# Graph convolution, expert mixtures and attention over 3327 token rows

A Trainium2 kernel in raw Bass, and a series of changes to it. Each change is traced through the code, then its result is given.

Tokens are held as 26 tiles of 128 rows, and the phases (graph layers, expert mixtures, attention) run as blocks in which each engine has its own instruction stream. In `expert_layers` each chunk of 256 routed rows is loaded with its expert's weights into one of two buffers. The rows are transposed on the tensor engine, and operands are split into a high and a low part by the scalar and vector engines so that three matmuls stand for one product. In `attend` the scalar engine exponentiates score tiles into a ring of `probs` slots, and the denominators are summed by the Pool, vector and tensor engines. Within a block the engines are ordered by counting semaphores, several of them seeded with `sem_inc` so that the first passes find their buffers free.

## The inputs

The reference program's inputs, by name, type and shape:

~~~text
x: float32 [3327, 256]
adj: float32 [3327, 3327]
L0_gnn_W: float32 [256, 256]
L0_gnn_b: float32 [256]
L0_ffn_gate_w: float32 [256, 8]
L0_ffn_gate_b: float32 [8]
L0_ffn_w1: float32 [8, 256, 1024]
L0_ffn_b1: float32 [8, 1024]
L0_ffn_w2: float32 [8, 1024, 256]
L0_ffn_b2: float32 [8, 256]
L1_gnn_W: float32 [256, 256]
L1_gnn_b: float32 [256]
L1_ffn_ln1_g: float32 [256]
L1_ffn_ln1_b: float32 [256]
L1_ffn_ln2_g: float32 [256]
L1_ffn_ln2_b: float32 [256]
L1_ffn_wq: float32 [256, 256]
L1_ffn_bq: float32 [256]
L1_ffn_wk: float32 [256, 256]
L1_ffn_bk: float32 [256]
L1_ffn_wv: float32 [256, 256]
L1_ffn_bv: float32 [256]
L1_ffn_wo: float32 [256, 256]
L1_ffn_bo: float32 [256]
L1_ffn_router_w: float32 [256, 8]
L1_ffn_router_b: float32 [8]
L1_ffn_w1: float32 [8, 256, 1024]
L1_ffn_b1: float32 [8, 1024]
L1_ffn_w2: float32 [8, 1024, 256]
L1_ffn_b2: float32 [8, 256]
~~~

## The kernel

This version passes the check below. Parts that the changes do not touch are left out, as marked.

~~~python
import numpy as np
from contextlib import ExitStack
import concourse.bass as bass
from concourse import mybir
F32 = mybir.dt.float32
F32R = mybir.dt.float32r
BF16 = mybir.dt.bfloat16
I32 = mybir.dt.int32
ALU = mybir.AluOpType
ACT = mybir.ActivationFunctionType
AX = mybir.AxisListType
ds = bass.ds
TOKENS, D, HID, EXPERTS, HEADS = 3327, 256, 1024, 8, 8
P = 128
DK = D // HEADS
NT = -(-TOKENS // P)
NP = NT * P
KT = D // P
HT = HID // P
LAST = TOKENS - (NT - 1) * P
CHUNK = 256
NCH = NP // CHUNK
HALF = NT // 2
TOP_K = 2
CAPACITY = int(np.ceil(TOKENS * 1.6 / EXPERTS))
HG = HEADS // 4
ZERO_COLS = 4096
LN_EPS, GNN_EPS = 1e-5, 1e-8
N_ROWS, N_COLS = 6, 8
# ... lines 30 to 34 left out
NAMES = []
def named(name):
    NAMES.append(name)
    return f"{name}_{len(NAMES)}"
class Count:
    def __init__(self, sem):
        self.sem, self.value = sem, 0
    def inc(self, ins):
        ins.then_inc(self.sem, 1)
        self.value += 1
    def settle(self, eng):
        eng.wait_ge(self.sem, self.value)
def constants(nc, m, t, s):
    made, loaded = s("made"), s("params_loaded")
# ... lines 49 to 52 left out
    with nc.sbuf_tensor(named("adj_rows"), [P, 2, NP], F32) as adj_rows, \
            nc.sbuf_tensor(named("zeros"), [P, ZERO_COLS], F32) as zeros, \
            nc.sbuf_tensor(named("iota_i"), [P, 64], I32) as iota_i, \
# ... lines 56 to 80 left out
        def _(act):
            for dst, src in ((m.wg0, t["W0"]), (m.wg1, t["W1"]), (m.gate, t["gate"]), (m.router, t["router"]),
                             (m.rows, t["rows"]), (m.cols, t["cols"]), (m.bias8, t["bias8"])):
                act.dma_start(dst[:], src).then_inc(loaded, 16)
            act.wait_ge(zero_made, 1)
            for slots, rows in ((m.slots0, MOE0_CHUNKS * 2), (m.slots1, MOE1_CHUNKS * 2)):
                view = slots[0:rows * P, :].rearrange("(p n) d -> p (n d)", n=rows)
                for n in range(0, rows * D, ZERO_COLS):
                    w = min(ZERO_COLS, rows * D - n)
                    act.dma_start(view[:, n:n + w], zeros[:, 0:w]).then_inc(zero_done, 16)
                    zero_dmas.append(n)
            act.wait_ge(loaded, 16 * 7)
            act.wait_ge(zero_done, 16 * len(zero_dmas))
        @block.sync
        def _(sp):
            sp.dma_start(m.x[:], t["x"]).then_inc(x_loaded, 16)
            with sp.Fori(0, NT // 2) as i:
                for k in range(2):
                    sp.wait_ge(rows_summed, i * 2 + k + 1)
                    sp.dma_start(adj_rows[:, k, :], t["adj"][ds(i * 2 * P + k * P, P), :]).then_inc(rows_loaded[k], 16)
            sp.wait_ge(x_loaded, 16)
        @block.vector
        def _(dve):
            dve.sem_inc(rows_summed, 2)
            dve.memset(zeros[:], 0.0).then_inc(zero_made, 1)
            with dve.Fori(0, NT // 2) as i:
                for k in range(2):
                    dve.wait_ge(rows_loaded[k], i * 16 + 16)
                    dve.tensor_reduce(m.deg[:, ds(i * 2 + k, 1)], adj_rows[:, k, :], AX.X, ALU.add)\
                       .then_inc(rows_summed, 1)
            dve.wait_ge(rows_summed, NT + 2)
# ... lines 112 to 120 left out
def inverse_roots(nc, m, s):
    guard, rooted = s("guarded"), s("rooted")
    with nc.sbuf_tensor(named("deg_tmp"), [P, 4, NT], F32) as tmp, nc.Block() as block:
        @block.vector
        def _(dve):
            c = Count(guard)
            c.inc(dve.tensor_scalar(tmp[:, 0, :], m.deg[:], GNN_EPS, None, ALU.add))
            c.inc(dve.tensor_scalar(tmp[:, 1, :], m.deg[:], 1e-34, None, ALU.max))
            c.inc(dve.tensor_scalar(tmp[:, 2, :], m.deg[:], 0.0, None, ALU.is_gt))
            inverse_root(dve, c, rooted, 1, m.dis0[:], tmp[:, 0, :], tmp[:, 3, :])
            inverse_root(dve, c, rooted, 2, m.dis1[:], tmp[:, 1, :], tmp[:, 3, :])
            c.inc(dve.tensor_tensor(m.dis1[:], m.dis1[:], tmp[:, 2, :], ALU.mult))
            c.settle(dve)
        @block.scalar
        def _(act):
            act.wait_ge(guard, 2)
            act.activation(m.dis0[:], tmp[:, 0, :], ACT.Sqrt).then_inc(rooted, 1)
            act.activation(m.dis1[:], tmp[:, 1, :], ACT.Sqrt).then_inc(rooted, 1)
def normalise(nc, m, s, src, dst):
    stats, rooted, applied = s("stats"), s("var_rooted"), s("applied")
    with nc.sbuf_tensor(named("bn_st"), [P, NT, 6], F32) as st, nc.sbuf_tensor(named("bn_mv"), [P, NT, 2], F32) as mv, \
            nc.sbuf_tensor(named("bn_rs"), [P, NT], F32) as rs, nc.sbuf_tensor(named("bn_nb"), [P, NT], F32) as nb, \
            nc.sbuf_tensor(named("bn_vr"), [P, NT], F32) as vr, \
            nc.Block() as block:
        @block.vector
        def _(dve):
            c = Count(stats)
            for k in range(NT):
                c.inc(dve.bn_stats(st[:, k, :], src[:, k, :]))
            c.settle(dve)
            for k in range(NT):
                c.inc(dve.bn_aggr(mv[:, k, :], st[:, k, :]))
            c.settle(dve)
            c.inc(dve.tensor_scalar(vr[:], mv[:, :, 1], LN_EPS, None, ALU.add))
            inverse_root(dve, c, rooted, 1, rs[:], vr[:], nb[:])
            dve.scalar_tensor_tensor(nb[:], mv[:, :, 0], -1.0, rs[:], ALU.mult, ALU.mult).then_inc(applied, 1)
            with dve.Fori(0, NT // 2) as i:
                dve.tensor_scalar(dst[:, ds(i, 1), :], src[:, ds(i, 1), :],
                                  mv[:, ds(i, 1), 0:1].rearrange("p a b -> p (a b)"),
                                  rs[:, ds(i, 1)], ALU.subtract, ALU.mult)
            dve.drain()
        @block.scalar
        def _(act):
            act.wait_ge(stats, 2 * NT + 1)
            act.activation(rs[:], vr[:], ACT.Sqrt).then_inc(rooted, 1)
            act.wait_ge(applied, 1)
            with act.Fori(NT // 2, NT) as i:
                act.activation(dst[:, ds(i, 1), :], src[:, ds(i, 1), :], ACT.Identity,
                               bias=nb[:, ds(i, 1)], scale=rs[:, ds(i, 1)])
            act.drain()
def transposed_products(nc, m, s, src, products, take_act, take_dve, n_psum, affine=None, tail_sp=None):
    turned, copied, multiplied = s("turned"), s("copied"), s("multiplied")
    act_took, dve_took = s("act_took"), s("dve_took")
    with nc.sbuf_tensor(named("xt"), [P, 2, KT, P], F32) as xt, nc.psum_tensor(named("ps_turn"), [P, 2, 512], F32) as ps_turn, \
            nc.psum_tensor(named("ps_prod"), [P, 2, n_psum, 512], F32) as ps, nc.Block() as block:
        @block.tensor
        def _(pe):
            def turn(k):
                if k >= 2:
                    pe.wait_ge(copied, k - 1)
                for j in range(KT):
                    last = pe.transpose(ps_turn[:, k % 2, j * P:(j + 1) * P], src[:, k, j * P:(j + 1) * P], m.ident[:])
                last.then_inc(turned, 1)
            def multiply(k):
                pe.wait_ge(copied, k + 1)
                if k >= 2:
                    pe.wait_ge(act_took, k - 1)
                    pe.wait_ge(dve_took, k - 1)
                products(pe, xt[:, k % 2], ps[:, k % 2]).then_inc(multiplied, 1)
            turn(0)
            for k in range(NT):
                if k + 1 < NT:
                    turn(k + 1)
                multiply(k)
        @block.scalar
        def _(act):
            def copy(k):
# ... lines 198 to 204 left out
                if not affine:
                    last = act.activation(xt[:, k % 2].rearrange("p j n -> p (j n)"), ps_turn[:, k % 2, 0:D], ACT.Copy)
                last.then_inc(copied, 1)
            copy(0)
# ... lines 209 to 215 left out
        def _(dve):
            for k in range(NT):
                dve.wait_ge(multiplied, k + 1)
                take_dve(dve, k, ps[:, k % 2], act_took, dve_took)
            dve.wait_ge(dve_took, NT)
        if tail_sp:
            @block.sync
            def _(sp):
                tail_sp(sp, act_took, dve_took)
def graph_layer(nc, m, t, s, w, dis, bias, relu):
    with nc.sbuf_tensor(named("y_hi"), [P, NT, D], F32R) as y_hi, nc.sbuf_tensor(named("y_lo"), [P, NT, D], F32R) as y_lo:
# ... lines 227 to 230 left out
        def take_act(act, k, ps, took):
            act.activation(y_hi[:, k, :], ps[:, 0, 0:D], ACT.Copy, scale=dis[:, k:k + 1]).then_inc(took, 1)
        def take_dve(dve, k, ps, act_took, took):
            dve.wait_ge(act_took, k + 1)
            dve.scalar_tensor_tensor(y_lo[:, k, :], ps[:, 0, 0:D], dis[:, k:k + 1], y_hi[:, k, :].bitcast(F32),
                                     ALU.mult, ALU.subtract).then_inc(took, 1)
        transposed_products(nc, m, s, m.xhat, products, take_act, take_dve, 1)
        loaded = [s("adj_loaded0"), s("adj_loaded1")]
        hi_made, lo_made, used = s("hi_made"), s("lo_made"), s("halves_used")
        summed, taken, chain = s("chunk_summed"), s("chunk_taken"), s("taking")
        with nc.sbuf_tensor(named("adj_raw"), [P, 2, HALF * CHUNK], F32) as raw, \
                nc.sbuf_tensor(named("adj_hi"), [P, 2, HALF, CHUNK], F32R) as hi, \
                nc.sbuf_tensor(named("adj_lo"), [P, 2, HALF, CHUNK], F32R) as lo, \
                nc.sbuf_tensor(named("gnn_tmp"), [P, 2, D], F32) as tmp, \
                nc.psum_tensor(named("ps_gnn"), [P, 2, 512], F32) as ps, nc.Block() as block:
            @block.sync
            def _(sp):
                with sp.Fori(0, NCH) as c:
                    for k in range(2):
                        sp.wait_ge(lo_made, c * 2 + k + 1)
                        sp.dma_start(raw[:, k, :], t["adjT"][ds(c, 1), k].rearrange("a p n -> p (a n)")).then_inc(loaded[k], 16)
            @block.scalar
            def _(act):
                def split_hi(c, k):
                    act.wait_ge(loaded[k], c * 16 + 16)
                    if k == 0:
                        act.wait_ge(used, c + 1)
                    else:
                        act.wait_ge(summed, c * 2 + 2)
                    act.activation(hi[:, k].rearrange("p j n -> p (j n)"), raw[:, k, :], ACT.Copy).then_inc(hi_made, 1)
                with act.Fori(0, NCH) as c:
                    for k in range(2):
                        split_hi(c, k)
                act.wait_ge(hi_made, 2 * NCH)
            @block.tensor
            def _(pe):
                pe.sem_inc(used, 1)
                pe.sem_inc(summed, 2)
                with pe.Fori(0, NCH) as c:
                    for k in range(2):
                        pe.wait_ge(hi_made, c * 2 + k + 1)
                        pe.wait_ge(lo_made, c * 2 + k + 3)
                        for i in range(2):
                            if k == 0:
                                pe.wait_ge(taken, c * 2 + i + 1)
                            for j in range(HALF):
                                rows = slice(i * P, (i + 1) * P)
                                n = k * HALF + j
                                out = ps[:, i, 0:D]
# ... lines 280 to 287 left out
            def _(dve):
                dve.sem_inc(lo_made, 2)
                dve.sem_inc(taken, 2)
                def split_lo(c, k):
                    dve.wait_ge(hi_made, c * 2 + k + 1)
                    dve.tensor_tensor(lo[:, k].rearrange("p j n -> p (j n)"), raw[:, k, :],
                                      hi[:, k].rearrange("p j n -> p (j n)").bitcast(F32), ALU.subtract).then_inc(lo_made, 1)
                def take(c):
                    for i in range(2):
                        xs = m.x[:, ds(c * 2 + i, 1), :].rearrange("p a d -> p (a d)")
                        dve.wait_ge(summed, c * 2 + i + 3)
                        dve.scalar_tensor_tensor(tmp[:, i, :], ps[:, i, 0:D], dis[:, ds(c * 2 + i, 1)], bias,
                                                 ALU.mult, ALU.add).then_inc(taken, 1)
                        dve.wait_ge(taken, c * 2 + i + 3)
# ... lines 302 to 313 left out
def mixture_routes(nc, m, s, bias, top, capacity, chunks, slot_sets, weights):
    c_act, c_dve, c_pe = s("route_exp"), s("route_dve"), s("route_sums")
    with ExitStack() as ctx:
        def sb(name, shape, dt=F32):
            return ctx.enter_context(nc.sbuf_tensor(named("rt_" + name), shape, dt))
# ... lines 319 to 327 left out
        ps = ctx.enter_context(nc.psum_tensor(named("ps_rank"), [P, 2, 512], F32))
        block = ctx.enter_context(nc.Block())
        W = NT * EXPERTS
        rounds = 1 if capacity is None else 2
        def over_experts(a):
            return a.rearrange("p (t a) -> p t a", a=1).broadcast_to([P, NT, EXPERTS])
        def by_expert(a):
            return a.rearrange("p (a e) -> p a e", a=1).broadcast_to([P, NT, EXPERTS])
        @block.vector
        def _(dve):
# ... lines 338 to 343 left out
            do(dve.tensor_reduce(best[:], mask[:], AX.X, ALU.max))
            do(dve.tensor_tensor(key[:], mask[:], over_experts(best[:]), ALU.subtract))
            dve.wait_ge(c_act, 1)
            do(dve.tensor_reduce(total[:], prob[:], AX.X, ALU.add))
# ... lines 348 to 398 left out
            for n, (hot, (put, get)) in enumerate(zip(rows_of, slot_sets)):
                do(dve.tensor_tensor(key[:], hot[:], rank[:], ALU.mult))
                do(dve.tensor_reduce(best[:], key[:], AX.X, ALU.add))
                do(dve.scalar_tensor_tensor(total[:], m.token_f[:], float(chunks * CHUNK + n * NP), best[:],
                                            ALU.add, ALU.subtract))
                do(dve.tensor_tensor(total[:], total[:], fine[:], ALU.mult))
                do(dve.tensor_tensor(put[:], total[:], best[:], ALU.add))
                do(dve.tensor_scalar(get[:], best[:], float(chunks * CHUNK - 1), None, ALU.min))
        @block.scalar
        def _(act):
            act.wait_ge(c_dve, 3)
            act.activation(prob[:], key[:], ACT.Exp).then_inc(c_act, 1)
        @block.tensor
        def _(pe):
            for r in range(rounds):
                pe.wait_ge(c_dve, mask_at[r])
                flat = mask[:].rearrange("p t e -> p (t e)")
                pe.matmul(ps[:, 0, 0:W], m.before[:], flat, start=True, stop=True)
                pe.matmul(ps[:, 1, 0:W], m.ones[:], flat, start=True, stop=True).then_inc(c_pe, 1)
def mixture_scatter(nc, m, s, rows, slots, puts):
    sent = s("rows_sent")
    with nc.Block() as block:
        @block.gpsimd
        def _(pool):
            for put in puts:
                for k in range(NT):
                    pool.indirect_dma_start(out=slots, out_offset=bass.IndirectOffsetOnAxis(put[:, k:k + 1], 0),
                                            in_=rows[:, k, :], in_offset=None).then_inc(sent, 16)
            pool.wait_ge(sent, 16 * NT * len(puts))
def expert_layers(nc, m, t, s, layer, chunks, slots, results):
    loaded = [s("expert_loaded0"), s("expert_loaded1")]
    bias_loaded = [s("bias_loaded0"), s("bias_loaded1")]
    turned, rows_hi, rows_lo = s("ex_turned"), s("ex_rows_hi"), s("ex_rows_lo")
    weights_hi, weights_lo = s("ex_weights_hi"), s("ex_weights_lo")
    hidden_ps, gelu_made, hidden_hi, hidden_lo = s("ex_hidden_ps"), s("ex_gelu"), s("ex_hidden_hi"), s("ex_hidden_lo")
    out_ps, out_made = s("ex_out_ps"), s("ex_out_made")
    stored, res_free = [s("ex_stored0"), s("ex_stored1")], s("ex_res_free")
    w1_d, w2_d, b1_d, b2_d = (t[f"{n}_{layer}"] for n in ("w1", "w2", "b1", "b2"))
    TT = CHUNK // P
    W = KT * HID
    PAIRS = HT // 2
    with ExitStack() as ctx:
        def sb(name, shape, dt=F32):
            return ctx.enter_context(nc.sbuf_tensor(named("ex_" + name), shape, dt))
        w, w_hi, w_lo = sb("w", [P, 2, 2, W]), sb("w_hi", [P, 2, 2, W], F32R), sb("w_lo", [P, 2, 2, W], F32R)
        b1, b2 = sb("b1", [P, 2, HT]), sb("b2", [P, 2, D])
        rows = sb("rows", [P, 2, TT, D])
        rt_hi, rt_lo = sb("rt_hi", [P, KT, CHUNK], F32R), sb("rt_lo", [P, KT, CHUNK], F32R)
        hid, hid_hi, hid_lo = sb("hid", [P, HT, CHUNK]), sb("hid_hi", [P, HT, CHUNK], F32R), sb("hid_lo", [P, HT, CHUNK], F32R)
        res = sb("res", [P, 2, TT, D])
        ps_t = ctx.enter_context(nc.psum_tensor(named("ps_ex_t"), [P, KT, 512], F32))
        ps_h = ctx.enter_context(nc.psum_tensor(named("ps_ex_h"), [P, 4, 512], F32))
        ps_o = ctx.enter_context(nc.psum_tensor(named("ps_ex_o"), [P, TT, 512], F32))
        block = ctx.enter_context(nc.Block())
        def each_chunk(eng, one):
            with eng.Fori(0, chunks // 2 - 1) as i:
                one(i * 2, 0, True)
                one(i * 2 + 1, 1, True)
            one(chunks - 2, 0, True)
            one(chunks - 1, 1, False)
        @block.sync
        def _(sp):
            with sp.Fori(0, chunks // 2) as i:
                for k in range(2):
                    n = i * 2 + k
                    sp.wait_ge(weights_lo, n * 2 + 2)
                    e = sp.value_load(m.owner[0:1, ds(n, 1)], min_val=0, max_val=EXPERTS - 1)
                    sp.dma_start(rows[:, k], slots[ds(i * 2 * CHUNK + k * CHUNK, CHUNK), :].rearrange("(a p) d -> p a d", p=P)).then_inc(loaded[k], 16)
                    for dst, src in ((w[:, k, 0, :], w1_d), (w[:, k, 1, :], w2_d)):
                        sp.dma_start(dst, src[ds(e, 1)].rearrange("a p n -> (a p) n")).then_inc(loaded[k], 16)
                    sp.wait_ge(out_made, n + 1)
                    for dst, src in ((b1[:, k, :], b1_d), (b2[:, k, :], b2_d)):
                        sp.dma_start(dst, src[ds(e, 1)].rearrange("a p n -> (a p) n")).then_inc(bias_loaded[k], 16)
        def arrived(eng, n, k):
            eng.wait_ge(loaded[k], n * 24 + (48 - 24 * k))
        @block.tensor
        def _(pe):
            def turn(n, k):
                arrived(pe, n, k)
                for a in range(TT):
                    for j in range(KT):
                        last = pe.transpose(ps_t[:, j, a * P:(a + 1) * P], rows[:, k, a, j * P:(j + 1) * P], m.ident[:])
                last.then_inc(turned, 1)
            def three(out, hi, lo, by_hi, by_lo, start, stop):
                pe.matmul(out, hi, by_hi, start=start, stop=False)
                pe.matmul(out, hi, by_lo, start=False, stop=False)
                return pe.matmul(out, lo, by_hi, start=False, stop=stop)
            turn(0, 0)
            def one(n, k, has_next):
                pe.wait_ge(rows_lo, n + 1)
                pe.wait_ge(weights_lo, n * 2 + 5)
                for h in range(HT):
                    pe.wait_ge(gelu_made, n * HT + (h + 1))
                    for j in range(KT):
                        at = slice(j * HID + h * P, j * HID + (h + 1) * P)
                        last = three(ps_h[:, h % 4, 0:CHUNK], w_hi[:, k, 0, at], w_lo[:, k, 0, at],
                                     rt_hi[:, j, :], rt_lo[:, j, :], j == 0, j == KT - 1)
                    last.then_inc(hidden_ps, 1)
                if has_next:
                    turn(n + 1, 1 - k)
                pe.wait_ge(out_made, n + 2)
                pe.wait_ge(hidden_lo, n * PAIRS + 2 * PAIRS)
                pe.wait_ge(weights_lo, n * 2 + 6)
                for a in range(TT):
                    for h in range(HT):
                        at, rows_at = slice(h * D, (h + 1) * D), slice(a * P, (a + 1) * P)
                        last = three(ps_o[:, a, 0:D], hid_hi[:, h, rows_at], hid_lo[:, h, rows_at],
                                     w_hi[:, k, 1, at], w_lo[:, k, 1, at], h == 0, h == HT - 1)
                last.then_inc(out_ps, 1)
            each_chunk(pe, one)
        @block.scalar
        def _(act):
            act.sem_inc(gelu_made, 4)
            def prepare(n, k):
                act.wait_ge(turned, n + 1)
                act.activation(rt_hi[:], ps_t[:, :, 0:CHUNK], ACT.Copy).then_inc(rows_hi, 1)
                arrived(act, n, k)
                for layer in range(2):
                    act.activation(w_hi[:, k, layer, :], w[:, k, layer, :], ACT.Copy).then_inc(weights_hi, 1)
            prepare(0, 0)
            def one(n, k, has_next):
                act.wait_ge(bias_loaded[k], n * 16 + (32 - 16 * k))
                for h in range(HT):
                    act.wait_ge(hidden_ps, n * HT + (h + 1))
                    if h % 2 == 0:
                        act.wait_ge(hidden_lo, n * PAIRS + (h // 2 + 1))
                    act.activation(hid[:, h, :], ps_h[:, h % 4, 0:CHUNK], ACT.Gelu, bias=b1[:, k, h:h + 1]).then_inc(gelu_made, 1)
                if has_next:
                    prepare(n + 1, 1 - k)
            each_chunk(act, one)
        @block.vector
        def _(dve):
            dve.sem_inc(out_ps, 1)
            dve.sem_inc(out_made, 2)
            dve.sem_inc(hidden_lo, PAIRS)
            dve.sem_inc(weights_lo, 4)
            def prepare(n, k):
                dve.wait_ge(rows_hi, n + 1)
                dve.tensor_tensor(rt_lo[:], ps_t[:, :, 0:CHUNK], rt_hi[:].bitcast(F32), ALU.subtract).then_inc(rows_lo, 1)
                for layer in range(2):
                    dve.wait_ge(weights_hi, n * 2 + (layer + 1))
                    dve.tensor_tensor(w_lo[:, k, layer, :], w[:, k, layer, :], w_hi[:, k, layer, :].bitcast(F32),
                                      ALU.subtract).then_inc(weights_lo, 1)
            prepare(0, 0)
            def one(n, k, has_next):
                dve.wait_ge(out_ps, n + 1)
                for q in range(PAIRS):
                    two = slice(2 * q, 2 * q + 2)
                    dve.wait_ge(gelu_made, n * HT + (2 * q + 6))
                    dve.tensor_copy(hid_hi[:, two, :], hid[:, two, :]).then_inc(hidden_hi, 1)
                    dve.wait_ge(hidden_hi, n * PAIRS + (q + 1))
                    dve.tensor_tensor(hid_lo[:, two, :], hid[:, two, :], hid_hi[:, two, :].bitcast(F32), ALU.subtract).then_inc(hidden_lo, 1)
                if has_next:
                    prepare(n + 1, 1 - k)
                dve.wait_ge(bias_loaded[k], n * 16 + (32 - 16 * k))
                dve.wait_ge(out_ps, n + 2)
                dve.wait_ge(res_free, n + 1)
                dve.tensor_tensor(res[:, k], ps_o[:, :, 0:D], b2[:, k, :].rearrange("p (a d) -> p a d", a=1).broadcast_to([P, TT, D]),
                                  ALU.add).then_inc(out_made, 1)
            each_chunk(dve, one)
            dve.wait_ge(out_made, chunks + 2)
        @block.gpsimd
        def _(pool):
            pool.sem_inc(res_free, 2)
            with pool.Fori(0, chunks // 2) as i:
                for k in range(2):
                    n = i * 2 + k
                    pool.wait_ge(out_made, n + 3)
                    pool.dma_start(results[ds(i * 2 * CHUNK + k * CHUNK, CHUNK), :].rearrange("(a p) d -> p a d", p=P),
                                   res[:, k]).then_inc(stored[k], 16)
                    pool.wait_ge(stored[k], i * 16 + 16)
                    pool.sem_inc(res_free, 1)
def mixture_gather(nc, m, s, results, gets, weights, x):
    RING = 4
    come = [s(f"row_come{k}") for k in range(RING)]
    added = s("row_added")
    with nc.sbuf_tensor(named("got"), [P, RING, D], F32) as got, nc.Block() as block:
        jobs = [(k, c) for k in range(NT) for c in range(len(gets))]
        @block.gpsimd
        def _(pool):
            for n, (k, c) in enumerate(jobs):
                if n >= RING:
                    pool.wait_ge(added, n - RING + 1)
                pool.indirect_dma_start(out=got[:, n % RING, :], out_offset=None, in_=results,
                                        in_offset=bass.IndirectOffsetOnAxis(gets[c][:, k:k + 1], 0)).then_inc(come[n % RING], 16)
        @block.vector
        def _(dve):
            for n, (k, c) in enumerate(jobs):
                dve.wait_ge(come[n % RING], 16 * (n // RING) + 16)
                if n:
                    dve.wait_ge(added, n)
                dve.scalar_tensor_tensor(x[:, k, :], got[:, n % RING, :], weights[c][:, k:k + 1], x[:, k, :],
                                         ALU.mult, ALU.add).then_inc(added, 1)
            dve.wait_ge(added, len(jobs))
def gate_logits(nc, m, s, src, w):
    def products(pe, xt, ps):
        for j in range(KT):
            last = pe.matmul(ps[:, 0, 0:EXPERTS], xt[:, j, :], w[:, j, :], start=j == 0, stop=j == KT - 1)
        return last
    def take_act(act, k, ps, took):
        act.activation(m.logits[:, k, :], ps[:, 0, 0:EXPERTS], ACT.Copy).then_inc(took, 1)
    def take_dve(dve, k, ps, act_took, took):
        dve.sem_inc(took, 1)
    transposed_products(nc, m, s, src, products, take_act, take_dve, 1)
def mixture(nc, m, t, s, layer, src, gate, bias, capacity, chunks, slots, results, x):
    n_rows = TOP_K if capacity is None else 1
    with ExitStack() as ctx:
        def sb(name, shape, dt=F32):
            return ctx.enter_context(nc.sbuf_tensor(f"mx{layer}_" + name, shape, dt))
        slot_sets = [(sb(f"put{c}", [P, NT], I32), sb(f"get{c}", [P, NT], I32)) for c in range(n_rows)]
        weights = [sb(f"weight{c}", [P, NT]) for c in range(n_rows)]
        gate_logits(nc, m, s, src, gate)
        mixture_routes(nc, m, s, bias, TOP_K, capacity, chunks, slot_sets, weights)
        mixture_scatter(nc, m, s, src, slots, [put for put, _ in slot_sets])
        expert_layers(nc, m, t, s, layer, chunks, slots, results)
        mixture_gather(nc, m, s, results, [get for _, get in slot_sets], weights, x)
# ... lines 615 to 618 left out
        def _(dve):
            dve.tensor_tensor(m.x[:], m.x[:], m.rows[:, row:row + 1, :].broadcast_to([P, NT, D]), ALU.add).then_inc(done, 1)
            dve.wait_ge(done, 1)
# ... lines 622 to 625 left out
        def _(sp):
            sp.dma_start(m.x_kept, m.x[:].rearrange("p t d -> p (t d)")).then_inc(stored, 16)
            sp.wait_ge(stored, 16)
def project(nc, m, t, s):
    loaded, kept = s("qkv_loaded"), [s("qk_kept0"), s("qk_kept1")]
    G = 2 * HG
    with nc.sbuf_tensor(named("wqk"), [P, 2, KT, D], F32) as wqk, nc.sbuf_tensor(named("wv"), [P, KT, D], F32) as wv, \
            nc.sbuf_tensor(named("qk_hi"), [P, 2, G, P], F32R) as hi, nc.sbuf_tensor(named("qk_lo"), [P, 2, G, P], F32R) as lo:
        with nc.Block() as block:
            @block.sync
            def _(sp):
                sp.dma_start(wqk[:, 0], t["wq"]).then_inc(loaded, 16)
                sp.dma_start(wqk[:, 1], t["wk"]).then_inc(loaded, 16)
                sp.dma_start(wv[:], t["wv"]).then_inc(loaded, 16)
                sp.wait_ge(loaded, 48)
        def products(pe, xt, ps):
            for g in range(G):
# ... lines 643 to 655 left out
        def take_dve(dve, k, ps, act_took, took):
            dve.tensor_tensor(m.xhat[:, k, :], ps[:, 1, 0:D], m.rows[:, 4, :], ALU.add)
            dve.wait_ge(act_took, k + 1)
            for g in range(G):
                last = dve.scalar_tensor_tensor(lo[:, k % 2, g, :], ps[:, 0, g * P:(g + 1) * P], m.cols[:, 4 + g:5 + g],
                                                hi[:, k % 2, g, :].bitcast(F32), ALU.add, ALU.subtract)
            last.then_inc(took, 1)
        def store(sp, act_took, dve_took):
            for k in range(NT):
                sp.wait_ge(act_took, k + 1)
                sp.wait_ge(dve_took, k + 1)
                for n, part in enumerate((hi, lo)):
                    sp.dma_start(m.qk[n, :, :, k * P:(k + 1) * P].rearrange("g p n -> p g n"),
                                 part[:, k % 2].bitcast(F32)).then_inc(kept[k % 2], 16)
            for k in range(2):
                sp.wait_ge(kept[k], 16 * NT)
        transposed_products(nc, m, s, m.xhat, products, take_act, take_dve, 2,
                            affine=(m.cols[:, 0:2], m.cols[:, 2:4]), tail_sp=store)
KEYS = 512
STACK = 3 * DK
FOUR = 4
RING = 4
POOL_TILES = [k for k in range(NT - 4) if k % 3 != 2]
DVE_TILES = [k for k in range(NT - 20) if k % 3 == 2]
def up_to(tiles, k):
    return sum(x <= k for x in tiles) if k >= 0 else -sum(x > NT + k for x in tiles)
def attend(nc, m, t, s):
    KC = -(-NP // KEYS)
    QT = CHUNK // P
    N_MAX = QT * FOUR * KC
    SPREAD = 3
    WO_AT = 8
    ahead = [("max", c) for c in range(N_MAX)] + [("row", half) for half in range(2)]
    finish = [("out", a) for a in range(QT)]
    def uses(b, has_next):
        last = finish if not (isinstance(b, int) and b <= 0) else []
        return ahead[:WO_AT] + last + ahead[WO_AT:] if has_next else last
    N_USES = len(ahead) + len(finish)
    PER_HG = len(ahead) * NCH + len(finish) * NCH
    scale = float(DK) ** -0.5
    k_loaded = [s(f"k_loaded{h}") for h in range(FOUR)]
    q_loaded, wo_loaded = [s("q_loaded0"), s("q_loaded1")], s("wo_loaded")
# ... lines 698 to 701 left out
    with ExitStack() as ctx:
        def sb(name, shape, dt=F32):
            return ctx.enter_context(nc.sbuf_tensor(named("at_" + name), shape, dt))
        def pb(name, shape):
            return ctx.enter_context(nc.psum_tensor("ps_" + name, shape, F32))
# ... lines 707 to 713 left out
        block = ctx.enter_context(nc.Block())
        def blocks(eng, one):
            for hg in range(HG):
                one(hg, -1, 1, True)
                one(hg, 0, 0, True)
                with eng.Fori(0, (NCH - 3) // 2) as i:
                    one(hg, i * 2 + 1, 1, True)
                    one(hg, i * 2 + 2, 0, True)
# ... lines 722 to 730 left out
        def _(sp):
            sp.dma_start(wo[:], t["wo"]).then_inc(wo_loaded, 16)
            def load_queries(hg, b, par):
                sp.wait_ge(scored, hg * NCH * NT + 2 * NT if isinstance(b, int) else b * NT + (hg * NCH + 1) * NT)
                for r, part in enumerate((0, 1, 0)):
                    sp.dma_start(qst[r * DK:(r + 1) * DK, par, :, :].bitcast(F32),
                                 m.qk[part, hg, :, ds(b * CHUNK, CHUNK)].rearrange("(h p) n -> p h n", p=DK)).then_inc(q_loaded[par], 16)
            for hg in range(HG):
                load_queries(hg, 0, 0)
                for h in range(FOUR):
                    for r, part in enumerate((0, 0, 1)):
                        sp.dma_start(kst[r * DK:(r + 1) * DK, h, :].bitcast(F32),
                                     m.qk[part, HG + hg, h * DK:(h + 1) * DK, :]).then_inc(k_loaded[h], 16)
                with sp.Fori(0, NCH // 2) as i:
                    load_queries(hg, i * 2 + 1, 1)
                    load_queries(hg, i * 2 + 2, 0)
        def sum_tiles(eng, hg, b, par, k, tiles, total, added):
            g = b + hg * NCH
            n = tiles.index(k)
            if n == 0:
                return
            eng.wait_ge(exped, g * NT + (k + 3))
            if n == 1:
                eng.wait_ge(summed, g + 1)
                eng.tensor_tensor(total[:, par], probs[:, slot(par, tiles[0])], probs[:, slot(par, k)], ALU.add)\
                   .then_inc(added, 2)
            else:
                eng.wait_ge(added, g * len(tiles) + (n + RING))
                eng.tensor_tensor(total[:, par], total[:, par], probs[:, slot(par, k)], ALU.add).then_inc(added, 1)
        @block.gpsimd
        def _(pool):
            pool.memset(kst[STACK:STACK + 1].bitcast(F32), 1.0).then_inc(ones_row, 1)
            pool.sem_inc(pool_added, RING)
            def one(hg, b, par, has_next):
                if isinstance(b, int) and b < 0:
                    return
                for k in POOL_TILES:
                    sum_tiles(pool, hg, b, par, k, POOL_TILES, pool_sum, pool_added)
            blocks(pool, one)
        @block.tensor
        def _(pe):
            pe.sem_inc(scored, 2 * NT)
            pe.sem_inc(used, RING)
            pe.sem_inc(summed, 2)
            def use_x(hg, b, par, kind, c, u):
                if kind == "max":
# ... lines 777 to 809 left out
            def sums(par, source, rows, stop):
# ... lines 811 to 813 left out
                return last
            direct = [k for k in range(NT) if k not in POOL_TILES and k not in DVE_TILES]
            def values(hg, b, par, k):
                g = b + hg * NCH
                pe.wait_ge(exped, g * NT + (k + 3))
                rows = LAST if k == NT - 1 else P
                for h in range(FOUR):
                    lanes = slice(h * DK, (h + 1) * DK)
                    last = pe.matmul(ps_oz[lanes, par, 0, :], m.xhat[0:rows, k, (hg * FOUR + h) * DK:(hg * FOUR + h + 1) * DK],
                                     probs[0:rows, slot(par, k), h, :], start=k == 0, stop=k == NT - 1,
# ... lines 824 to 827 left out
            def one(hg, b, par, has_next):
                first = isinstance(b, int) and b < 0
                todo = [(kind, c, uses_before(hg, b) + n) for n, (kind, c) in enumerate(uses(b, has_next))]
                if first and hg == 0:
                    pe.wait_ge(ones_row, 1)
                    pe.wait_ge(wo_loaded, 16)
                if has_next:
                    if first:
                        pe.wait_ge(q_loaded[0], 48 * (hg * (NCH // 2 + 1) + 1))
                    elif par == 0:
                        pe.wait_ge(q_loaded[1], b * 24 + 48 * (hg * (NCH // 2) + 1))
                    else:
                        pe.wait_ge(q_loaded[0], b * 24 + (24 + 48 * (hg * (NCH // 2 + 1) + 1)))
                if first:
                    for kind, c, u in todo:
                        use_x(hg, b, par, kind, c, u)
                    return
                g = b + hg * NCH
                done = [0]
                def use_up_to(n):
                    n = min(n, len(todo) - 2) if has_next and n < len(todo) else min(n, len(todo))
                    while done[0] < n:
                        use_x(hg, b, par, *todo[done[0]])
                        done[0] += 1
                for k in range(NT):
                    goal = [len(todo) * (SPREAD * k + j + 1) // (SPREAD * (NT - 2)) for j in range(SPREAD)]
                    scores(hg, b, par, k, lambda: use_up_to(goal[0]))
                    use_up_to(goal[1])
                    if k:
                        values(hg, b, par, k - 1)
                    use_up_to(goal[2])
                values(hg, b, par, NT - 1)
                pe.wait_ge(dve_added, g * len(DVE_TILES) + (len(DVE_TILES) + RING))
                sums(par, dve_sum[:, par], P, False)
                pe.wait_ge(pool_added, g * len(POOL_TILES) + (len(POOL_TILES) + RING))
                sums(par, pool_sum[:, par], P, True).then_inc(summed, 1)
                if not has_next:
                    for n in range(QT):
                        use_x(hg, b + 1, par, "out", n, (hg + 1) * PER_HG - QT + n)
            blocks(pe, one)
        @block.scalar
        def _(act):
            act.sem_inc(exped, 2)
            def one(hg, b, par, has_next):
                if isinstance(b, int) and b < 0:
                    if hg:
                        act.wait_ge(used, hg * NCH * NT + RING)
                        act.wait_ge(pool_added, hg * NCH * len(POOL_TILES) + RING)
                        act.wait_ge(dve_added, hg * NCH * len(DVE_TILES) + RING)
                    return
                g = b + hg * NCH
                for k in range(NT):
                    act.wait_ge(scored, g * NT + (k + 1 + 2 * NT))
                    act.wait_ge(used, g * NT + (k + 1))
                    act.wait_ge(pool_added, g * len(POOL_TILES) + (up_to(POOL_TILES, k - RING) + RING))
                    act.wait_ge(dve_added, g * len(DVE_TILES) + (up_to(DVE_TILES, k - RING) + RING))
                    act.activation(probs[:, slot(par, k)], ps_s[:, k % 2], ACT.Exp, scale=scale).then_inc(exped, 1)
            blocks(act, one)
        @block.vector
        def _(dve):
            dve.sem_inc(x_free, 2)
            dve.sem_inc(dve_added, RING)
            def divide(hg, b, par):
                g = b + hg * NCH
# ... lines 892 to 895 left out
            def read_x(hg, b, par, kind, c, u):
# ... lines 897 to 904 left out
                elif kind == "row":
                    dve.tensor_scalar(qst[STACK:STACK + 1, 1 - par, c * 2:c * 2 + 2, :].rearrange("p h n -> p (h n)"),
                                      ps_x[STACK:STACK + 1, c, :], -1.0, None, ALU.mult).then_inc(x_free, 1)
                    if c == 1:
                        dve.wait_ge(x_free, u + 3)
                        dve.sem_inc(rows_made, 1)
                else:
                    xs = m.x[:, ds(b * QT + (c - QT), 1), :].rearrange("p a d -> p (a d)")
                    dve.tensor_tensor(xs, ps_x[:, c, 0:D], xs, ALU.add).then_inc(x_free, 1)
            def one(hg, b, par, has_next):
                first = isinstance(b, int) and b < 0
                todo = [(kind, c, uses_before(hg, b) + n) for n, (kind, c) in enumerate(uses(b, has_next))]
                if not first and not (isinstance(b, int) and b == 0):
                    divide(hg, b - 1, 1 - par)
                at = {}
                for n, k in enumerate(DVE_TILES):
                    at.setdefault(min(len(todo), len(todo) * (k + 2) // (NT - 2)), []).append(k)
                for n in range(len(todo) + 1):
                    if not first:
                        for k in at.get(n, []):
                            sum_tiles(dve, hg, b, par, k, DVE_TILES, dve_sum, dve_added)
                    if n < len(todo):
                        read_x(hg, b, par, *todo[n])
                if not has_next:
                    divide(hg, b, par)
                    for n in range(QT):
                        read_x(hg, b + 1, par, "out", n, (hg + 1) * PER_HG - QT + n)
# ... lines 932 to 940 left out
def second_mixture(nc, m, t, s):
    normalise(nc, m, s, m.x, m.xhat)
    scaled, loaded = s("ln2_scaled"), s("x_back")
    with nc.sbuf_tensor(named("x_back"), [P, NT, D], F32) as back, nc.Block() as block:
        @block.sync
        def _(sp):
            sp.dma_start(back[:].rearrange("p t d -> p (t d)"), m.x_kept).then_inc(loaded, 16)
        @block.vector
        def _(dve):
            dve.tensor_tensor(m.xhat[:], m.xhat[:], m.rows[:, 2:3, :].broadcast_to([P, NT, D]), ALU.mult).then_inc(scaled, 1)
            dve.wait_ge(scaled, 1)
            dve.tensor_tensor(m.xhat[:], m.xhat[:], m.rows[:, 3:4, :].broadcast_to([P, NT, D]), ALU.add).then_inc(scaled, 1)
            dve.wait_ge(loaded, 16)
            dve.tensor_tensor(m.x[:], m.x[:], back[:], ALU.add).then_inc(scaled, 1)
            dve.wait_ge(scaled, 3)
    mixture(nc, m, t, s, 1, m.xhat, m.router, m.bias8[:, 1, :], CAPACITY, MOE1_CHUNKS, m.slots1, m.results1, m.x)
class Memory:
    def __init__(self, nc, ctx):
        def sb(name, shape, dt=F32):
            return ctx.enter_context(nc.sbuf_tensor("k_" + name, shape, dt))
        def dram(name, shape):
            return nc.dram_tensor(name, shape, F32).ap()
# ... lines 963 to 978 left out
def program(nc, t, out, phases="gnn0 moe0 gnn1 att moe1"):
    NAMES.clear()
    with ExitStack() as ctx:
        used = [0]
        def stage():
            stack = ExitStack()
            def sem(name):
                used[0] += 1
                return stack.enter_context(nc.semaphore(f"{name}_{used[0]}"))
# ... lines 988 to 1023 left out
                def _(sp):
                    sp.dma_start(out, m.x[:]).then_inc(put, 16)
                    sp.wait_ge(put, 16)
# ... lines 1027 to 1034 left out
    def by_feature(w):
        return w.reshape(KT, P, -1).transpose(1, 0, 2)
# ... lines 1037 to 1051 left out
def kernel(**inputs):
# ... lines 1053 to 1056 left out
    t = {n: nc.dram_tensor(n, a.shape, F32, kind="ExternalInput").ap() for n, a in arrays.items()}
    out = nc.dram_tensor("out", (P, NT, D), F32, kind="ExternalOutput").ap()
# ... lines 1059 to 1062 left out
~~~

## The check

Each version is built for the chip and then run in the instruction-level simulator with its race detector on. The run must end, and the outputs must be finite and agree with the reference within bounds. A version can fail by a data race (a PSUM bank conflict among them), a semaphore race, a deadlock, NaN or inf, wrong values, a read of memory that it has not written, or a refusal by the build. The simulator fills memory that was never written with NaN and refuses most reads of bytes that still belong to an earlier tile.

## Change 1, to the kernel above

~~~diff
--- before.py
+++ after.py
@@ -486,7 +486,7 @@
             turn(0, 0)
             def one(n, k, has_next):
                 pe.wait_ge(rows_lo, n + 1)
-                pe.wait_ge(weights_lo, n * 2 + 5)
+                pe.wait_ge(weights_lo, n * 2 + 1)
                 for h in range(HT):
                     pe.wait_ge(gelu_made, n * HT + (h + 1))
                     for j in range(KT):
~~~

The tensor engine's wait on `weights_lo` ahead of the hidden-layer matmuls in `expert_layers` drops from `n * 2 + 5` to `n * 2 + 1`. Two things are to be checked: whether `weights_lo`, given `dve.sem_inc(weights_lo, 4)`, reaches the new count only after `w_lo[:, k, 0, :]` holds chunk `n`, and whether the waits before those matmuls order them after the scalar engine's write of `w_hi[:, k, 0, :]`.

`dve.sem_inc(weights_lo, 4)` seeds the count, and `prepare(n, k)` on the vector engine adds one per layer. Layer 0 of chunk `n` therefore brings `weights_lo` to 4 + 2n + 1 = 2n + 5. The count 2n + 1 lies two chunks earlier: chunk 0 awaits 1, which the seed alone satisfies, so nothing orders the matmuls after `w_lo[:, k, 0, :]`.

In `one`, two other waits stand before chunk 0's first matmul. `gelu_made` is awaited at 1 and seeded with 4. `rows_lo` rises with the 512-column `rt_lo` subtraction, which waits only for `rows_hi`. The scalar engine raises `rows_hi` with an instruction that stands before the copy into `w_hi[:, k, layer, :]`.

That copy covers `W` = 2048 columns. The Trainium skill's ScalarE page gives one element per cycle per lane at 1.2 GHz, about 1.7 µs, while the subtraction takes about 0.7 µs. The tensor engine is released during the copy. `three` reads `hi` first, and no wait orders it after the copy, so the matmuls can read `w_hi` bytes not yet written for this buffer.

Verdict: it reads memory that it has not written, or goes out of bounds.

Result: the version read memory that it had not written, or went out of bounds.

~~~text
RuntimeError: Attempt to read data for sbuf tensor ex_w_hi_46 (id: 75) accessed memory that's potentially conflicting with
  - y_lo_11 (line 226, 
~~~

## Change 2, to the kernel above

~~~diff
--- before.py
+++ after.py
@@ -497,8 +497,8 @@
                 if has_next:
                     turn(n + 1, 1 - k)
                 pe.wait_ge(out_made, n + 2)
-                pe.wait_ge(hidden_lo, n * PAIRS + 2 * PAIRS)
-                pe.wait_ge(weights_lo, n * 2 + 6)
+                pe.wait_ge(hidden_lo, n * HT + 2 * HT)
+                pe.wait_ge(weights_lo, n * 2 + 2)
                 for a in range(TT):
                     for h in range(HT):
                         at, rows_at = slice(h * D, (h + 1) * D), slice(a * P, (a + 1) * P)
~~~

Before the output matmuls in `expert_layers`, the tensor engine's `hidden_lo` wait becomes `n * HT + 2 * HT`, and its `weights_lo` wait becomes `n * 2 + 2`. Two things are to be checked: whether the vector engine's increments bring `hidden_lo` to the new count in every chunk, and whether `weights_lo` at the new count implies that `w_lo[:, k, 1, :]` holds chunk `n`.

`dve.sem_inc(hidden_lo, PAIRS)` seeds 4, and each chunk's loop over `range(PAIRS)` adds 4. After chunk `n` the count is 4n + 8. The tensor engine now awaits 8n + 16, so in chunk 0 it needs 16 where the vector engine's chunk 0 gives 8.

`weights_lo` is seeded with 4, so layer 1 of chunk `n` lands at 2n + 6. The new count 2n + 2 is met in chunk 0 by the seed and says nothing about `w_lo[:, k, 1, :]`. That wait stands after the `hidden_lo` wait in the same stream and is not reached.

The circle closes in chunk 0. The vector engine finishes its four pairs, and `prepare(1, 1)` also runs, since `turn(n + 1, 1 - k)` precedes the tensor engine's wait. It then stops at `dve.wait_ge(out_ps, n + 2)`, needing 2 against a seed of 1. `out_ps` rises past its seed only with the output matmuls, which stand behind `hidden_lo` at 16. Further `hidden_lo` increments lie in chunk 1, past the vector engine's stop.

Verdict: it deadlocks.

Result: the version deadlocked.

~~~text
DeadlockException: Deadlock detected!
simulate(): machine quiescent with 5 timeline(s) still parked — deadlock:
  Core 0: DVE waits for PE, PE waits for DVE.
  The program has branches, so an instruction said to be still to come may never run.
  Core 0: DVE is stuck at I-2924 (EventSemaphore, just before kernel.py:556): ex_out_ps_52 (Sem151) is 1 and must be >= 2. PE I-2280 (Matmult, kernel.py:485) would add 1, but comes 48 instructions after I-2231, where PE is stuck; 3 more instructions would add to it.
  Core 0: PE is stuck at I-2231 (RegisterAlu, just before kernel.py:483): ex_hidden_lo_51 (Sem150) is 8 and must be >= 16. DVE I-2879 (TensorTensor, kernel.py:550) adds 1 on each pass of its loop, and DVE is stuck in that loop at I-2924; 15 more instructions would add to it.
[cut]
~~~

## Change 3, to the kernel above

~~~diff
--- before.py
+++ after.py
@@ -427,7 +427,6 @@
             pool.wait_ge(sent, 16 * NT * len(puts))
 def expert_layers(nc, m, t, s, layer, chunks, slots, results):
     loaded = [s("expert_loaded0"), s("expert_loaded1")]
-    bias_loaded = [s("bias_loaded0"), s("bias_loaded1")]
     turned, rows_hi, rows_lo = s("ex_turned"), s("ex_rows_hi"), s("ex_rows_lo")
     weights_hi, weights_lo = s("ex_weights_hi"), s("ex_weights_lo")
     hidden_ps, gelu_made, hidden_hi, hidden_lo = s("ex_hidden_ps"), s("ex_gelu"), s("ex_hidden_hi"), s("ex_hidden_lo")
@@ -436,7 +435,6 @@
     w1_d, w2_d, b1_d, b2_d = (t[f"{n}_{layer}"] for n in ("w1", "w2", "b1", "b2"))
     TT = CHUNK // P
     W = KT * HID
-    PAIRS = HT // 2
     with ExitStack() as ctx:
         def sb(name, shape, dt=F32):
             return ctx.enter_context(nc.sbuf_tensor(named("ex_" + name), shape, dt))
@@ -461,16 +459,13 @@
             with sp.Fori(0, chunks // 2) as i:
                 for k in range(2):
                     n = i * 2 + k
-                    sp.wait_ge(weights_lo, n * 2 + 2)
+                    sp.wait_ge(out_made, n + 1)
                     e = sp.value_load(m.owner[0:1, ds(n, 1)], min_val=0, max_val=EXPERTS - 1)
                     sp.dma_start(rows[:, k], slots[ds(i * 2 * CHUNK + k * CHUNK, CHUNK), :].rearrange("(a p) d -> p a d", p=P)).then_inc(loaded[k], 16)
-                    for dst, src in ((w[:, k, 0, :], w1_d), (w[:, k, 1, :], w2_d)):
+                    for dst, src in ((w[:, k, 0, :], w1_d), (w[:, k, 1, :], w2_d), (b1[:, k, :], b1_d), (b2[:, k, :], b2_d)):
                         sp.dma_start(dst, src[ds(e, 1)].rearrange("a p n -> (a p) n")).then_inc(loaded[k], 16)
-                    sp.wait_ge(out_made, n + 1)
-                    for dst, src in ((b1[:, k, :], b1_d), (b2[:, k, :], b2_d)):
-                        sp.dma_start(dst, src[ds(e, 1)].rearrange("a p n -> (a p) n")).then_inc(bias_loaded[k], 16)
         def arrived(eng, n, k):
-            eng.wait_ge(loaded[k], n * 24 + (48 - 24 * k))
+            eng.wait_ge(loaded[k], n * 40 + (80 - 40 * k))
         @block.tensor
         def _(pe):
             def turn(n, k):
@@ -486,7 +481,7 @@
             turn(0, 0)
             def one(n, k, has_next):
                 pe.wait_ge(rows_lo, n + 1)
-                pe.wait_ge(weights_lo, n * 2 + 5)
+                pe.wait_ge(weights_lo, n * 2 + 1)
                 for h in range(HT):
                     pe.wait_ge(gelu_made, n * HT + (h + 1))
                     for j in range(KT):
@@ -497,8 +492,8 @@
                 if has_next:
                     turn(n + 1, 1 - k)
                 pe.wait_ge(out_made, n + 2)
-                pe.wait_ge(hidden_lo, n * PAIRS + 2 * PAIRS)
-                pe.wait_ge(weights_lo, n * 2 + 6)
+                pe.wait_ge(hidden_lo, n * HT + 2 * HT)
+                pe.wait_ge(weights_lo, n * 2 + 2)
                 for a in range(TT):
                     for h in range(HT):
                         at, rows_at = slice(h * D, (h + 1) * D), slice(a * P, (a + 1) * P)
@@ -517,12 +512,13 @@
                     act.activation(w_hi[:, k, layer, :], w[:, k, layer, :], ACT.Copy).then_inc(weights_hi, 1)
             prepare(0, 0)
             def one(n, k, has_next):
-                act.wait_ge(bias_loaded[k], n * 16 + (32 - 16 * k))
+                act.wait_ge(out_ps, n + 1)
                 for h in range(HT):
                     act.wait_ge(hidden_ps, n * HT + (h + 1))
-                    if h % 2 == 0:
-                        act.wait_ge(hidden_lo, n * PAIRS + (h // 2 + 1))
+                    act.wait_ge(hidden_lo, n * HT + (h + 1))
                     act.activation(hid[:, h, :], ps_h[:, h % 4, 0:CHUNK], ACT.Gelu, bias=b1[:, k, h:h + 1]).then_inc(gelu_made, 1)
+                    act.wait_ge(gelu_made, n * HT + (h + 5))
+                    act.activation(hid_hi[:, h, :], hid[:, h, :], ACT.Copy).then_inc(hidden_hi, 1)
                 if has_next:
                     prepare(n + 1, 1 - k)
             each_chunk(act, one)
@@ -530,8 +526,7 @@
         def _(dve):
             dve.sem_inc(out_ps, 1)
             dve.sem_inc(out_made, 2)
-            dve.sem_inc(hidden_lo, PAIRS)
-            dve.sem_inc(weights_lo, 4)
+            dve.sem_inc(hidden_lo, HT)
             def prepare(n, k):
                 dve.wait_ge(rows_hi, n + 1)
                 dve.tensor_tensor(rt_lo[:], ps_t[:, :, 0:CHUNK], rt_hi[:].bitcast(F32), ALU.subtract).then_inc(rows_lo, 1)
@@ -542,15 +537,11 @@
             prepare(0, 0)
             def one(n, k, has_next):
                 dve.wait_ge(out_ps, n + 1)
-                for q in range(PAIRS):
-                    two = slice(2 * q, 2 * q + 2)
-                    dve.wait_ge(gelu_made, n * HT + (2 * q + 6))
-                    dve.tensor_copy(hid_hi[:, two, :], hid[:, two, :]).then_inc(hidden_hi, 1)
-                    dve.wait_ge(hidden_hi, n * PAIRS + (q + 1))
-                    dve.tensor_tensor(hid_lo[:, two, :], hid[:, two, :], hid_hi[:, two, :].bitcast(F32), ALU.subtract).then_inc(hidden_lo, 1)
+                for h in range(HT):
+                    dve.wait_ge(hidden_hi, n * HT + (h + 1))
+                    dve.tensor_tensor(hid_lo[:, h, :], hid[:, h, :], hid_hi[:, h, :].bitcast(F32), ALU.subtract).then_inc(hidden_lo, 1)
                 if has_next:
                     prepare(n + 1, 1 - k)
-                dve.wait_ge(bias_loaded[k], n * 16 + (32 - 16 * k))
                 dve.wait_ge(out_ps, n + 2)
                 dve.wait_ge(res_free, n + 1)
                 dve.tensor_tensor(res[:, k], ps_o[:, :, 0:D], b2[:, k, :].rearrange("p (a d) -> p a d", a=1).broadcast_to([P, TT, D]),
~~~

In `expert_layers`, biases load with weights on `loaded[k]`, the scalar engine makes `hid_hi`, the vector engine makes `hid_lo` per `h`, and semaphore counts are rewritten. Two things are to be checked: whether the `out_ps` and `hidden_lo` waits protect `hid`, `hid_hi` and `w_hi` from early overwriting, and whether `out_made` and `loaded[k]` counts order each load of `rows`, `w`, `b1` and `b2` against its readers.

`out_ps` is seeded with 1, so `act.wait_ge(out_ps, n + 1)` means chunk n - 1's output matmuls are done. They were the last readers of `hid_hi` and of `w_hi[:, 1 - k]`, which `prepare(n + 1, 1 - k)` rewrites. `hidden_lo` is seeded with 8 and rises once per `h`, so 8n + h + 1 marks chunk n - 1's `hid_lo` for that `h`, the vector engine's last read of `hid[:, h, :]`. The output matmuls await 8n + 16 = 8 + 8(n + 1).

`out_made` is seeded with 2, so a load that awaits n + 1 follows chunk n - 2's result addition, which reads `b2` and comes after that chunk's transposes, splits, Gelus and matmuls. Five loads raise `loaded[k]` by 80 per use, and `arrived` awaits 80i + 80 for either `k`. The scalar engine passes it before its Gelus, and the vector engine follows through `weights_hi`.

Without a seed, `weights_lo` is 2n + 1 and 2n + 2 exactly when chunk `n`'s two layers are made. `turn(n + 1, 1 - k)` needs chunk n + 1's loads, and these await chunk n - 1's addition, so no circle forms.

Verdict: it passes the check.

Result: the version passed the check.

## Change 4, on top of change 3

~~~diff
--- before.py
+++ after.py
@@ -481,7 +481,7 @@
             turn(0, 0)
             def one(n, k, has_next):
                 pe.wait_ge(rows_lo, n + 1)
-                pe.wait_ge(weights_lo, n * 2 + 1)
+                pe.wait_ge(weights_lo, n * 2 + 5)
                 for h in range(HT):
                     pe.wait_ge(gelu_made, n * HT + (h + 1))
                     for j in range(KT):
~~~

The tensor engine's wait on `weights_lo` ahead of the hidden-layer matmuls in `expert_layers` rises from `n * 2 + 1` to `n * 2 + 5`. Two things are to be checked: whether the vector engine can bring `weights_lo` to that count before chunk `n`'s hidden matmuls have run, and whether the increments over all chunks cover the count awaited in the last chunk.

In the version it starts from, `weights_lo` has no seed. The vector engine's `prepare(n, k)` adds one per layer, so after `prepare(0, 0)` the count is 2. The tensor engine now awaits 5 before chunk 0's hidden matmuls. The next increments belong to `prepare(n + 1, 1 - k)`, which the vector engine reaches only after its loop over `h` in chunk 0.

That loop begins at `dve.wait_ge(hidden_hi, n * HT + (h + 1))`, needing 1. `hidden_hi` is raised by the scalar engine's copy into `hid_hi[:, h, :]`, behind a Gelu that awaits `hidden_ps` at 1. `hidden_ps` is raised by the tensor engine's hidden matmuls, which stand behind `weights_lo` at 5. Vector waits for scalar, scalar for tensor, tensor for vector: the circle closes in chunk 0.

The totals fall short as well. All chunks together give 2 * `chunks` increments, while the last chunk awaits 2(`chunks` - 1) + 5 = 2 * `chunks` + 3, three more than exist. Chunk 0 stops first.

Verdict: it deadlocks.

Result: the version deadlocked.

~~~text
DeadlockException: Deadlock detected!
simulate(): machine quiescent with 6 timeline(s) still parked — deadlock:
  Core 0: DVE waits for ACT, ACT waits for PE, PE waits for DVE.
  The program has branches, so an instruction said to be still to come may never run.
  Core 0: DVE is stuck at I-2930 (TensorTensor, kernel.py:542): ex_hidden_hi_48 (Sem147) is 0 and must be >= 1. ACT I-2670 (Activation, kernel.py:521) would add 1, but comes 4 instructions after I-2665, where ACT is stuck; 31 more instructions would add to it.
  Core 0: ACT is stuck at I-2665 (EventSemaphore, just before kernel.py:519): ex_hidden_ps_46 (Sem145) is 0 and must be >= 1. PE I-2141 (Matmult, kernel.py:480) would add 1, but comes 6 instructions after I-17876, where PE is stuck; 31 more instructions would add to it.
[cut]
~~~
